# A change to a kernel

A Trainium2 kernel in raw Bass. Each change is traced through the code before it is run; then its result is given, and at the end why.

## The inputs

From the reference program:

~~~python
kernel_name = 'mk_hybrid_d2_jaxref_r8_e9b8e3'
~~~

The reference program's inputs, by name, type and shape:

~~~text
L0_attn_a_x: float32 [4, 1024, 128]
L0_attn_a_ln_gamma: float32 [128]
L0_attn_a_ln_beta: float32 [128]
L0_attn_a_W_up: float32 [128, 128]
L0_attn_a_b_up: float32 [128]
L0_attn_a_conv_w: float32 [64, 1, 3]
L0_attn_a_conv_b: float32 [64]
L0_attn_a_W_delta: float32 [64, 64]
L0_attn_a_b_delta: float32 [64]
L0_attn_a_W_B: float32 [64, 32]
L0_attn_a_W_C: float32 [64, 32]
L0_attn_a_A_log: float32 [64, 32]
L0_attn_a_D: float32 [64]
L0_attn_a_W_down: float32 [64, 128]
L0_attn_a_b_down: float32 [128]
L0_attn_b_W: float32 [128, 128]
L0_ffn_w_router: float32 [128]
L0_ffn_W_qkv: float32 [384, 128]
L0_ffn_W_out: float32 [128, 128]
L0_ffn_g1: float32 [128]
L0_ffn_g2: float32 [128]
L0_ffn_W1: float32 [341, 128]
L0_ffn_W2: float32 [341, 128]
L0_ffn_W3: float32 [128, 341]
L1_attn_a_WQ: float32 [128, 128]
L1_attn_a_WK: float32 [128, 128]
L1_attn_a_WV: float32 [128, 128]
L1_attn_a_WO: float32 [128, 128]
L1_attn_b_ln_g: float32 [128]
L1_attn_b_ln_b: float32 [128]
L1_attn_b_W_in: float32 [512, 128]
L1_attn_b_W_x: float32 [96, 256]
L1_attn_b_W_dt: float32 [256, 64]
L1_attn_b_b_dt: float32 [256]
L1_attn_b_W_out: float32 [128, 256]
L1_attn_b_conv_w: float32 [256, 1, 4]
L1_attn_b_conv_b: float32 [256]
L1_attn_b_A_log: float32 [256, 16]
L1_attn_b_D_param: float32 [256]
L1_attn_b_alpha: float32 [1]
L1_ffn_wqkv: float32 [2, 128, 1536]
L1_ffn_q_scale: float32 [2, 64]
L1_ffn_k_scale: float32 [2, 64]
L1_ffn_wo: float32 [2, 512, 128]
L1_ffn_ln_g: float32 [2, 128]
L1_ffn_ln_b: float32 [2, 128]
L1_ffn_w1: float32 [2, 128, 682]
L1_ffn_b1: float32 [2, 682]
L1_ffn_w2: float32 [2, 341, 128]
L1_ffn_b2: float32 [2, 128]
~~~

## The kernel

This version passes the check below. Parts that the changes do not touch are left out, as marked.

~~~python
from contextlib import ExitStack
import numpy as np
import concourse.bass as bass
from concourse import mybir
F32 = mybir.dt.float32
BF16 = mybir.dt.bfloat16
U32 = mybir.dt.uint32
ALU = mybir.AluOpType
ACT = mybir.ActivationFunctionType
AX_X = mybir.AxisListType.X
P = 128
D = 128
BATCH, SEQ = 4, 1024
TOK = BATCH * SEQ
TILES = TOK // P
# ... lines 16 to 21 left out
        self.sem, self.base = sem, 0
    def at(self, n):
        return self.base + n
# ... lines 25 to 28 left out
def layernorm(k, second_eps=None, pool_first=None, sp_first=None):
    nc = k.nc
    EPS = 1e-5
    X = k.X
    stats, moments, factor = (k.count(n) for n in ("ln_stats", "ln_moments", "ln_factor"))
    STEPS = 4 if second_eps is None else 9
    with ExitStack() as mem:
        def sb(name, shape):
            return mem.enter_context(nc.sbuf_tensor(k.name("ln_" + name), [P, TILES] + shape, F32))
        ST, MV = sb("stats", [6]), sb("moments", [2])
        VAR, RSTD, VAR2, RSTD2, LESS, SHIFT = (sb(n, []) for n in ("var", "rstd", "var2", "rstd2", "less", "shift"))
        block = mem.enter_context(nc.Block())
        def row(r, q):
            return r[:, TPB * q:TPB * (q + 1)]
        def tiles(q):
            return range(TPB * q, TPB * (q + 1))
        def of_act(t):
            return second_eps is None and t % 2 == 1
        @block.vector
        def _(dve):
            def aggregate(q):
                dve.wait_ge(stats.sem, stats.at(q + 1))
                for t in tiles(q):
                    mv = dve.bn_aggr(MV[:, t, :], ST[:, t, :])
                mv.then_inc(moments.sem, 1)
            for q in range(BATCH):
                for t in tiles(q):
                    st = dve.bn_stats(ST[:, t, :], X[:, t, :])
                st.then_inc(stats.sem, 1)
                if q:
                    aggregate(q - 1)
            aggregate(BATCH - 1)
            for q in range(BATCH):
                dve.wait_ge(factor.sem, factor.at(STEPS * q + 2))
                for t in tiles(q):
                    if not of_act(t):
                        dve.tensor_scalar(k.Zpad[:, k.zindex(t), :], X[:, t, :], MV[:, t, 0:1], RSTD[:, t:t + 1], ALU.subtract, ALU.mult)
        @block.sync
        def _(sp):
            if sp_first:
                sp_first(sp)
        @block.scalar
        def _(act):
            for q in range(BATCH):
                act.wait_ge(factor.sem, factor.at(STEPS * (q + 1)))
                for t in tiles(q):
                    if second_eps is not None:
                        act.activation(k.ZZ[:, t, :], X[:, t, :], ACT.Identity, scale=RSTD2[:, t:t + 1], bias=SHIFT[:, t:t + 1])
                    elif of_act(t):
                        act.activation(k.Zpad[:, k.zindex(t), :], X[:, t, :], ACT.Identity, scale=RSTD[:, t:t + 1], bias=SHIFT[:, t:t + 1])
        @block.gpsimd
        def _(pool):
            half = k.minus_half[:, 0:TPB]
            if pool_first:
                pool_first(pool)
            for q in range(BATCH):
                s = STEPS * q
                var = MV[:, TPB * q:TPB * (q + 1), 1]
                pool.wait_ge(moments.sem, moments.at(q + 1))
                pool.tensor_scalar(row(VAR, q), var, 1.0, EPS, ALU.mult, ALU.add).then_inc(factor.sem, 1)
                pool.wait_ge(factor.sem, factor.at(s + 1))
                pool.tensor_tensor(row(RSTD, q), row(VAR, q), half, ALU.pow).then_inc(factor.sem, 1)
                if second_eps is not None:
                    pool.wait_ge(factor.sem, factor.at(s + 2))
                    pool.tensor_tensor(row(VAR, q), var, row(RSTD, q), ALU.mult).then_inc(factor.sem, 1)
                    pool.wait_ge(factor.sem, factor.at(s + 3))
                    pool.tensor_tensor(row(VAR2, q), row(VAR, q), row(RSTD, q), ALU.mult).then_inc(factor.sem, 1)
                    pool.wait_ge(factor.sem, factor.at(s + 4))
                    pool.tensor_scalar(row(VAR, q), row(VAR2, q), 1.0, second_eps, ALU.mult, ALU.add).then_inc(factor.sem, 1)
                    pool.wait_ge(factor.sem, factor.at(s + 5))
                    pool.tensor_tensor(row(VAR2, q), row(VAR, q), half, ALU.pow).then_inc(factor.sem, 1)
                    pool.wait_ge(factor.sem, factor.at(s + 6))
                    pool.tensor_tensor(row(RSTD2, q), row(VAR2, q), row(RSTD, q), ALU.mult).then_inc(factor.sem, 1)
                pool.tensor_scalar(row(LESS, q), MV[:, TPB * q:TPB * (q + 1), 0], -1.0, 0.0, ALU.mult, ALU.add).then_inc(factor.sem, 1)
                pool.wait_ge(factor.sem, factor.at(s + STEPS - 1))
                pool.tensor_tensor(row(SHIFT, q), row(LESS, q), row(RSTD if second_eps is None else RSTD2, q), ALU.mult).then_inc(factor.sem, 1)
    for s in (stats, moments):
        s.passed(BATCH)
    factor.passed(STEPS * BATCH)
def scan(k, batches, halves_n, delta, du, parts, rows, stored, sel, a_col, fold, diag, u, out, gate, spare):
    nc = k.nc
    J, U = 16, 4
    M = fold.shape[1]
# ... lines 112 to 118 stand in the diff
    with ExitStack() as mem:
        b_lane = k.arena[4].rearrange("p (s t) -> p s t", t=SEQ)
# ... lines 121 to 126 stand in the diff
        def two(first):
            return k.psum[:, first * BANK:(first + 2) * BANK]
        def decay(s):
            return two(4 * (s % 2))
        def ahead(o, j, n):
            if isinstance(j, int) and j + n >= J:
                return (o + 1, j + n - J) if o + 1 < len(runs) else None
            return o, j + n
        def steps(eng, body, begin=None):
            for o in range(len(runs)):
                if begin:
                    begin(o)
                with eng.Fori(0, J // U - 2) as jj:
                    for s in range(U):
                        body(o, jj * U + s, s)
                for j in range(J - 2 * U, J):
                    body(o, j, j % U)
        @block.sync
        def _(sp):
            for s in credited:
                sp.sem_inc(s.sem, U)
            sp.wait_ge(*stored)
            def body(o, j, s):
                sp.wait_ge(input_up.sem, input_up.at(o * J + j - U + 1))
                for place, source in rows(runs[o][0], j):
                    sp.dma_start(b_lane[place, s % U, :], source).then_inc(lane_in[s % U].sem, 16)
            steps(sp, body)
        @block.tensor
        def _(pe):
            def spread_c(o, j):
                pe.wait_ge(weighted.sem, weighted.at(o * J + j))
                for c in range(2):
                    mm = pe.matmul(bank[2 + c], sel(j), parts(runs[o][0], c), start=True, stop=True)
                mm.then_inc(c_up.sem, 1)
            def begin(o):
                b, hf = runs[o]
                pe.wait_ge(y_taken.sem, y_taken.at(o))
                for c in range(2):
                    pe.matmul(bank[6 + c][0:M, :], diag(hf), u(b, hf, c), start=True, stop=False, skip_group_check=True)
            def body(o, j, s):
# ... lines 167 to 172 stand in the diff
                mm.then_inc(summed.sem, 1)
            spread_c(0, 0)
            steps(pe, body, begin)
        @block.scalar
        def _(act):
            def decay_of(o, j, s):
# ... lines 179 to 197 stand in the diff
            def scan_step(o, j, s):
                i = o * J + j
                dve.wait_ge(decay_up.sem, decay_up.at(i + 1))
                dve.wait_ge(input_up.sem, input_up.at(i + 1))
                dve.tensor_tensor_scan(state[s % U], decay(s), inputs[:, s % 2], 0.0, ALU.mult, ALU.add).then_inc(
                    scanned.sem, 1)
            def take(o):
                b, hf = runs[o]
                dve.wait_ge(summed.sem, summed.at((o + 1) * J))
                dve.tensor_tensor(out(b, hf), two(6)[0:M, :], gate(b, hf), ALU.mult).then_inc(y_taken.sem, 1)
            def body(o, j, s):
                i = o * J + j
# ... lines 210 to 223 stand in the diff
        s.passed(n * J // U * 16 * pieces)
def mamba_small(k):
    nc, w = k.nc, k.w
    DI, NS, KC = 64, 32, 3
    layernorm(k, second_eps=1e-5, sp_first=k.load_first)
    first_weights(k)
    A = k.arena
    FT = A[1]
    LEFT = k.arena_wide[:, 0:BATCH * (SEQ + KC - 1)].rearrange("p (b t) -> p b t", b=BATCH)
    R = A[3][0:DI].rearrange("p (b t) -> p b t", b=BATCH)
    DELTA = A[1].rearrange("p (b t) -> p b t", b=BATCH)
    U = A[0].rearrange("p (b t) -> p b t", b=BATCH)
    DU = A[2].rearrange("p (b t) -> p b t", b=BATCH)
    TMP = A[4].rearrange("p (s t) -> p s t", t=SEQ)
    PARTS = A[5].bitcast(BF16)[:, 0:BATCH * SEQ].rearrange("p (b t) -> p b t", b=BATCH)
    NPART = 3 * NS
    bank, psum = k.bank, k.psum
    def two(first):
        return psum[:, first * BANK:(first + 2) * BANK]
    names = ("turned", "normed", "left_up", "right_up", "left", "right", "conv", "u", "residual")
    turned, normed, left_up, right_up, left, right, conv, u_up, resid = cs = [k.count("m1_" + n) for n in names]
    mem = ExitStack()
    selt = mem.enter_context(nc.sbuf_tensor("m1_sel", [NPART, 16 * P], BF16))
    loaded, later = k.count("m1_sel_in"), k.count("later")
    with nc.Block() as block:
        @block.sync
        def _(sp):
            sp.dma_start(selt[:, :], k.dram["c_sel1"]).then_inc(loaded.sem, 16)
            k.load_later(sp, later)
            sp.wait_ge(loaded.sem, loaded.at(16))
        @block.tensor
        def _(pe):
            for b in range(BATCH):
                if b:
                    pe.wait_ge(normed.sem, normed.at(b))
                for j in range(TPB):
                    mm = pe.transpose(bank[j // 4][:, P * (j % 4):P * (j % 4 + 1)], k.ZZ[:, b * TPB + j, :], k.ident)
                mm.then_inc(turned.sem, 1)
                pe.wait_ge(normed.sem, normed.at(b + 1))
                if b:
                    pe.wait_ge(left.sem, left.at(b + 1))
                for c in range(2):
                    mm = pe.matmul(bank[2 + c], w["up_left2"], FT[:, b * SEQ + c * BANK:][:, 0:BANK], start=True, stop=True)
                mm.then_inc(left_up.sem, 1)
                if b:
                    pe.wait_ge(right.sem, right.at(b))
                for c in range(2):
                    mm = pe.matmul(bank[4 + c][0:DI, :], w["W_up"][:, DI:2 * DI], FT[:, b * SEQ + c * BANK:][:, 0:BANK],
                                   start=True, stop=True)
                mm.then_inc(right_up.sem, 1)
        @block.vector
        def _(dve):
            dve.memset(LEFT[:, :, 0:KC - 1], 0.0).then_inc(left.sem, 1)
            for b in range(BATCH):
                dve.wait_ge(turned.sem, turned.at(b + 1))
                dve.tensor_scalar(FT[:, b * SEQ:(b + 1) * SEQ], two(0), w["ln_gamma"], w["ln_beta"], ALU.mult,
                                  ALU.add).then_inc(normed.sem, 1)
                dve.wait_ge(left_up.sem, left_up.at(b + 1))
                dve.tensor_scalar(LEFT[:, b, KC - 1:], two(2), w["b_left2"], None, ALU.add).then_inc(left.sem, 1)
                dve.wait_ge(left.sem, left.at(b + 2))
                if b >= 2:
                    dve.wait_ge(u_up.sem, u_up.at(b - 1))
                acc = TMP[:, b % 2]
                dve.tensor_scalar(acc, LEFT[:, b, 0:SEQ], w["conv_w2"][:, 0:1], None, ALU.mult).then_inc(conv.sem, 1)
                for tap in range(1, KC):
                    dve.wait_ge(conv.sem, conv.at(KC * b + tap))
                    dve.scalar_tensor_tensor(out=acc, in0=LEFT[:, b, tap:tap + SEQ], scalar=w["conv_w2"][:, tap:tap + 1],
                                             in1=acc, op0=ALU.mult, op1=ALU.add).then_inc(conv.sem, 1)
        @block.scalar
        def _(act):
            for b in range(BATCH):
                act.wait_ge(right_up.sem, right_up.at(b + 1))
                act.activation(R[:, b, :], two(4)[0:DI, :], ACT.Silu, bias=w["b_right"]).then_inc(right.sem, 1)
                act.wait_ge(conv.sem, conv.at(KC * (b + 1)))
                act.activation(U[:, b, :], TMP[:, b % 2], ACT.Silu, bias=w["conv_b2"]).then_inc(u_up.sem, 1)
        @block.gpsimd
        def _(pool):
            bias = w["b_down_row"].unsqueeze(1).broadcast_to([P, TPB, D])
            for b in range(BATCH):
                pool.tensor_tensor(k.zpart(b), k.zpart(b), bias, ALU.add).then_inc(resid.sem, 1)
# ... lines 304 to 306 left out
    names = ("d_up", "b_up", "c_up", "soft", "d_taken", "first", "rest", "mid", "parts", "delta", "b_taken", "b_stored")
    d_up, b_up, c_up, soft, d_taken, first, rest, mid, done, delta_up, b_taken, b_stored = [k.count("m1p_" + n) for n in names]
    kept = nc.dram_tensor("scan_rows_small", (BATCH, NS, SEQ), F32).ap()
    ROWS = [k.zpart(b).rearrange("p j d -> p (j d)")[0:NS] for b in range(BATCH)]
    with nc.Block() as block:
# ... lines 312 to 318 left out
        def _(pe):
            for b in range(BATCH):
# ... lines 321 to 323 left out
                for c in range(2):
                    mm = pe.matmul(bank[c], w["delta2"], U[0:DI, b, c * BANK:(c + 1) * BANK], start=True, stop=True)
# ... lines 326 to 328 left out
                for c in range(2):
                    mm = pe.matmul(bank[2 + c][0:NS, :], w["bc3"][:, 0, 0:NS], U[0:DI, b, c * BANK:(c + 1) * BANK],
# ... lines 331 to 334 left out
                for c in range(2):
                    mm = pe.matmul(bank[4 + c][0:NPART, :], w["bc3"][:, 1, :], U[0:DI, b, c * BANK:(c + 1) * BANK],
                                   start=True, stop=True)
                mm.then_inc(c_up.sem, 1)
        @block.scalar
        def _(act):
            for b in range(BATCH):
# ... lines 342 to 345 left out
                act.activation(t, two(0), ACT.Abs, bias=w["b_delta2"]).then_inc(soft.sem, 1)
# ... lines 347 to 349 left out
                act.activation(ROWS[b], two(2)[0:NS, :], ACT.Copy).then_inc(b_taken.sem, 1)
                act.wait_ge(c_up.sem, c_up.at(b + 1))
                act.activation(PARTS[0:NPART, b, :], two(4)[0:NPART, :], ACT.Copy).then_inc(first.sem, 1)
# ... lines 353 to 358 left out
        def _(dve):
            for b in range(BATCH):
                dve.wait_ge(soft.sem, soft.at(3 * b + 1))
                dve.tensor_scalar(DELTA[:, b, :], two(0), w["b_delta2"], 0.0, ALU.add, ALU.max).then_inc(d_taken.sem, 1)
# ... lines 363 to 365 left out
                dve.tensor_tensor(TMP[0:NPART, 2 + b % 2, :], two(4)[0:NPART, :], PARTS[0:NPART, b, :],
# ... lines 367 to 374 left out
        def _(pool):
            for b in range(BATCH):
                pool.wait_ge(delta_up.sem, delta_up.at(b + 1))
                pool.tensor_tensor(DU[:, b, :], DELTA[:, b, :], U[:, b, :], ALU.mult)
    later_weights(k)
    scan(k, BATCH, 1, lambda b, hf: DELTA[:, b, :], lambda b, hf: DU[:, b, :],
# ... lines 381 to 385 left out
         lambda b, hf, c: U[:, b, c * BANK:(c + 1) * BANK], lambda b, hf: R[:, b, :], lambda b, hf: R[:, b, :],
         [k.zpart(b).rearrange("p j d -> p (j d)") for b in range(2)])
    mem.close()
    project_back(k, [R.rearrange("p b t -> p (b t)")], [w["W_down"]])
def project_back(k, sources, weights, batches=range(BATCH), scale=None):
    nc = k.nc
    up, added = k.count("back_up"), k.count("back_added")
# ... lines 393 to 417 left out
def mamba_large(k):
    nc, w, bank, psum = k.nc, k.w, k.bank, k.psum
# ... lines 420 to 425 left out
    turned, normed, resid = k.count("m7_turned"), k.count("m7_normed"), k.count("m7_residual")
# ... lines 427 to 446 left out
    U, DELTA, DU, R = (quad(k.arena[n]) for n in (0, 1, 2, 3))
# ... lines 448 to 452 left out
    stored = k.count("m7_stored")
    def two(first):
        return psum[:, first * BANK:(first + 2) * BANK]
    with ExitStack() as mem:
        selt = mem.enter_context(nc.sbuf_tensor("m7_sel", [NPART, NS * P], BF16))
        loaded = k.count("m7_sel_in")
# ... lines 459 to 463 left out
        for pair in range(BATCH // PAIR):
            channels(k, pair, two, FT, LEFT, U, R, TMP, HV, KC, PAIR)
            deltas(k, two, U, DELTA, DU, TMP, REST, PARTS, HV, PAIR, RANK, GAP, NPART, NS,
                   kept[pair * PAIR:(pair + 1) * PAIR], stored)
            scan(k, PAIR, HV, lambda b, hf: DELTA[:, hf, b, :], lambda b, hf: DU[:, hf, b, :],
# ... lines 469 to 472 left out
                 lambda hf: w["D7"][:, hf, :], lambda b, hf, c: U[:, hf, b, c * BANK:(c + 1) * BANK],
# ... lines 474 to 477 left out
def channels(k, pair, two, FT, LEFT, U, R, TMP, HV, KC, PAIR):
    nc, w, bank = k.nc, k.w, k.bank
    left_up, right_up, left, right, conv = cs = [k.count("m7c_" + n) for n in ("left_up", "right_up", "left", "right", "conv")]
    with nc.Block() as block:
# ... lines 482 to 494 left out
        def _(dve):
            dve.memset(LEFT[:, :, :, 0:KC - 1], 0.0).then_inc(left.sem, 1)
            for b in range(PAIR):
                for hf in range(HV):
                    n = b * HV + hf
                    dve.wait_ge(left_up.sem, left_up.at(n + 1))
                    dve.tensor_copy(LEFT[:, hf, b, KC - 1:], two(2 * hf)).then_inc(left.sem, 1)
# ... lines 502 to 509 left out
        def _(act):
            for b in range(PAIR):
                for hf in range(HV):
                    act.wait_ge(right_up.sem, right_up.at(b * HV + hf + 1))
                    act.activation(R[:, hf, b, :], two(4 + 2 * hf), ACT.Silu).then_inc(right.sem, 1)
                for hf in range(HV):
                    act.wait_ge(conv.sem, conv.at(KC * (b * HV + hf + 1)))
                    act.activation(U[:, hf, b, :], TMP[:, hf, b, :], ACT.Silu, bias=w["conv7_b"][:, hf:hf + 1])
# ... lines 518 to 521 left out
def deltas(k, two, U, DELTA, DU, TMP, REST, PARTS, HV, PAIR, RANK, GAP, NPART, NS, kept, stored):
    nc, w, bank = k.nc, k.w, k.bank
    names = ("t_up", "dt", "d_up", "b_up", "c_up", "size", "decay", "log", "d_taken", "first", "rest", "mid", "parts", "delta", "b_taken")
    (t_up, dt_in, d_up, b_up, c_up, size, decay, log, d_taken, first, rest, mid, done, delta_up,
     b_taken) = [k.count("m7d_" + n) for n in names]
    DT = REST[0:RANK, 2:2 + PAIR, :]
    ROWS = REST[0:NS, 4:4 + PAIR, :]
    with nc.Block() as block:
# ... lines 530 to 535 left out
        def _(pe):
            def part_b(b):
                if b:
                    pe.wait_ge(b_taken.sem, b_taken.at(b))
                for c in range(2):
                    for hf in range(HV):
                        mm = pe.matmul(bank[2 + c][0:NS, :], w["bc7"][:, 0, hf, 0:NS],
                                       U[:, hf, b, c * BANK:(c + 1) * BANK], start=hf == 0, stop=hf == HV - 1)
                mm.then_inc(b_up.sem, 1)
            def part_c(b):
                if b:
                    pe.wait_ge(rest.sem, rest.at(b))
                for c in range(2):
                    for hf in range(HV):
                        mm = pe.matmul(bank[4 + c][0:NPART, :], w["bc7"][:, 1, hf, :],
                                       U[:, hf, b, c * BANK:(c + 1) * BANK], start=hf == 0, stop=hf == HV - 1)
                mm.then_inc(c_up.sem, 1)
            for b in range(PAIR):
# ... lines 554 to 556 left out
                for c in range(2):
                    for hf in range(HV):
                        mm = pe.matmul(bank[c][0:RANK, :], w["w7_dtin"][:, hf, :], U[:, hf, b, c * BANK:(c + 1) * BANK],
# ... lines 560 to 573 left out
        def _(act):
            def take_b(b):
                act.wait_ge(b_up.sem, b_up.at(b + 1))
                act.activation(ROWS[:, b, :], two(2)[0:NS, :], ACT.Copy).then_inc(b_taken.sem, 1)
            def first_part(b):
                act.wait_ge(c_up.sem, c_up.at(b + 1))
                act.activation(PARTS[0:NPART, b, :], two(4)[0:NPART, :], ACT.Copy).then_inc(first.sem, 1)
# ... lines 581 to 584 left out
            for b in range(PAIR):
                take_b(b)
                for hf in range(HV):
                    act.wait_ge(d_up.sem, d_up.at(HV * b + hf + 1))
                    act.activation(TMP[:, hf, b, :], two(6 * hf), ACT.Abs, bias=w["b7_dt"][:, hf:hf + 1]).then_inc(size.sem, 1)
# ... lines 590 to 598 left out
        def _(dve):
            def take_dt(b):
                dve.wait_ge(t_up.sem, t_up.at(b + 1))
                dve.tensor_copy(DT[:, b, :], two(0)[0:RANK, :]).then_inc(dt_in.sem, 1)
            def leave(b):
                dve.wait_ge(first.sem, first.at(b + 1))
                dve.tensor_tensor(REST[0:NPART, b, :], two(4)[0:NPART, :], PARTS[0:NPART, b, :],
# ... lines 606 to 611 left out
            for b in range(PAIR):
                for hf in range(HV):
                    n = HV * b + hf
                    dve.wait_ge(size.sem, size.at(n + 1))
                    dve.tensor_scalar(DELTA[:, hf, b, :], two(6 * hf), w["b7_dt"][:, hf:hf + 1], 0.0, ALU.add,
# ... lines 617 to 627 left out
        def _(pool):
            for b in range(PAIR):
                for hf in range(HV):
                    pool.wait_ge(delta_up.sem, delta_up.at(HV * b + hf + 1))
                    pool.tensor_tensor(DU[:, hf, b, :], DELTA[:, hf, b, :], U[:, hf, b, :], ALU.mult)
    for s in (t_up, dt_in, b_up, c_up, b_taken, first, rest, mid, done):
# ... lines 634 to 643 left out
def turn_stream(k, into, stride, lead):
    nc, bank = k.nc, k.bank
    turned, taken = k.count("turned"), k.count("turned_taken")
    with nc.Block() as block:
# ... lines 648 to 653 left out
        def take(eng, copy, b):
            eng.wait_ge(turned.sem, turned.at(b + 1))
            copy(into[:, b * stride + lead:b * stride + lead + SEQ], k.psum[:, 2 * b * BANK:(2 * b + 2) * BANK])
# ... lines 657 to 661 left out
        def _(act):
            for b in range(1, BATCH, 2):
                take(act, act.copy, b)
    turned.passed(BATCH)
def band_attention(k):
    nc, w, bank = k.nc, k.w, k.bank
# ... lines 668 to 672 left out
    qw, q_up, scores, peak, probs, pt, pts, o_up, inverse, relu, added, cleared, resid = [k.count("band_" + n) for n in names]
    credited = (q_up, pts, relu, added, pt, o_up, inverse)
    with ExitStack() as mem:
        def sb(name, shape, dt=F32):
            return mem.enter_context(nc.sbuf_tensor("band_" + name, shape, dt))
# ... lines 678 to 681 left out
        with nc.Block() as block:
            @block.sync
            def _(sp):
                sp.dma_start(mask[:, :, :], k.dram["c_band"].rearrange("p (j c) -> p j c", j=TPB)).then_inc(cleared.sem, 16)
                for s in credited:
# ... lines 687 to 692 left out
        for s in credited:
# ... lines 694 to 704 left out
        with nc.Block() as block:
# ... lines 706 to 745 left out
            def _(act):
                def copy_q(i, s):
                    act.wait_ge(qw.sem, qw.at(i + 1))
                    act.copy(Q[:, s, :], bank[s][:, 0:P]).then_inc(q_up.sem, 1)
# ... lines 750 to 797 left out
def causal_attention(k):
    nc, w, bank = k.nc, k.w, k.bank
# ... lines 800 to 824 left out
    (qk_up, first, second, left, third, v_up, v_in, cleared, fed, s1_up, s1_free, s2_up, probs, pv, vs_in, o_in, sums_out,
     inverse, sums_in, peak, split, zeroed) = [k.count("causal_" + n) for n in names]
    written = [[k.count(f"causal_written{m}{b}") for b in range(BATCH)] for m in range(2)]
    loaded = [k.count(f"causal_loaded{s}") for s in range(SLOTS)]
    peaks_in = [k.count(f"causal_peaks_in{s}") for s in range(SLOTS)]
    with ExitStack() as mem:
        def sb(name, shape, dt=F32):
            return mem.enter_context(nc.sbuf_tensor("causal_" + name, shape, dt))
# ... lines 833 to 852 left out
        with nc.Block() as block:
# ... lines 854 to 912 left out
            def _(act):
                def part_two(i):
                    c, m = CH[i]
                    act.wait_ge(left.sem, left.at(i + 1))
                    act.copy(parts[c // 2 % 2][:, m, 1, (c % 2) * BANK:][:, 0:BANK], REST[:, i % 2, :]).then_inc(second.sem, 1)
                for i, (c, m) in enumerate(CH):
# ... lines 919 to 921 left out
                    act.copy(parts[c // 2 % 2][:, m, 0, (c % 2) * BANK:][:, 0:BANK], bank[i % 4]).then_inc(first.sem, 1)
# ... lines 923 to 945 left out
        second_units, after = [], {}
# ... lines 947 to 981 left out
        def rounds(eng, body):
            body(0, 0, False, 2, 0, 0)
            with eng.Fori(0, BATCH - 1) as b:
                for j in range(1, GROUPS + 1):
                    body(b * GROUPS + j, j % SLOTS, True, 2, b, j - 1)
            for r in range((BATCH - 1) * GROUPS + 1, ROUNDS):
                body(r, r % SLOTS, True, min(2, ROUNDS - 1 - r), BATCH - 1, r - 1 - (BATCH - 1) * GROUPS)
        with nc.Block() as block:
            @block.sync
            def _(sp):
# ... lines 992 to 1009 left out
                def body(r, s, before, more, b, g):
                    if before:
                        invert(r - 1)
                    if more:
                        maxima(r + 1, (s + 1) % SLOTS)
                    if not before:
                        sp.wait_ge(fed.sem, fed.at(1))
                        sp.dma_start(QK[PEAK:PEAK + PARTS, 3, 1, :], k.dram["c_ones"]).then_inc(loaded[3].sem, 16)
                        load_round(sp, 3, 3)
                    if before and (not isinstance(r, int) or r + 3 < ROUNDS):
                        sp.wait_ge(s2_up.sem, s2_up.at(r * N2))
                        load_round(sp, r + 3, (s + 3) % SLOTS)
                rounds(sp, body)
                invert(ROUNDS - 1)
            @block.gpsimd
            def _(pool):
                def split_maxima(r, n, s, count):
                    pool.wait_ge(s1_free.sem, s1_free.at(n + 1))
                    if count is not None:
                        pool.wait_ge(*count)
# ... lines 1030 to 1046 left out
                def body(r, s, before, more, b, g):
                    steps = ring_steps(before, more)
                    start = ring_start(r) if before else SHORT + LEAD
                    values(r)
                    if before and (not isinstance(r, int) or r + 3 < ROUNDS):
                        pool.wait_ge(s2_up.sem, s2_up.at(r * N2))
                        pool.wait_ge(vs_in.sem, vs_in.at(r + 1))
                        pool.sem_inc(fed.sem, 1)
                        pool.memset(QK[PEAK:PEAK + PARTS, (s + 3) % SLOTS, 0, :], 0.0).then_inc(zeroed.sem, 1)
                        pool.wait_ge(zeroed.sem, zeroed.at(r))
                    else:
                        pool.wait_ge(vs_in.sem, vs_in.at(r + 1))
                    if more:
                        turn = b + 1 + (1 if s == 0 and before else 0)
                        split_maxima(r + 1, start + steps.index(("turn", 0)), s, (peaks_in[s].sem, peaks_in[s].at(turn * 16 * PARTS)))
                rounds(pool, body)
            @block.tensor
            def _(pe):
# ... lines 1065 to 1139 left out
                def body(r, s, before, more, b, g):
                    steps = ring_steps(before, more)
                    start = ring_start(r) if before else SHORT + LEAD
                    fill = b + 1 + (1 if s == 0 and before else 0)
                    pe.wait_ge(peaks_in[s].sem, peaks_in[s].at(fill * 16 * PARTS))
                    done, spent = 0, 0
                    for kind, at, half, cost in items:
                        if kind == "second":
                            second(at, r, s)
                        elif at < TPB - 2:
                            values(at, half, r)
                        elif before:
                            values(at, half, r - 1)
                        spent += cost
                        goal = len(steps) * spent // whole if more else len(steps) * max(0, spent - start_of_end) // (whole - start_of_end)
                        while done < goal:
                            if steps[done] == soon[0]:
                                feed(r + 2, (s + 2) % SLOTS, b + 1 + (1 if s + 2 >= SLOTS or (s == 0 and before) else 0))
                            ring_step(steps[done], start + done, r, s, g)
                            done += 1
                rounds(pe, body)
# ... lines 1161 to 1165 left out
            def _(act):
                def outputs(r):
# ... lines 1168 to 1170 left out
                    act.copy(OT, k.psum[:, 6 * BANK:8 * BANK]).then_inc(o_in.sem, 1)
                def body(r, s, before, more, b, g):
                    for i, (kt, heads, size) in enumerate(second_units):
                        act.wait_ge(s2_up.sem, s2_up.at(r * N2 + i + 1))
                        if i == 0 or kt and after[kt - 1] == i:
                            act.wait_ge(pv.sem, pv.at(r * TPB + kt - 1))
                        base = (2 + 2 * (i % 2)) * BANK
                        if size > BANK:
                            place, into = k.psum[:, base + kt * P:base + 2 * BANK], PT[:, kt % 2, heads[0], kt * P:SEQ]
                        else:
                            stride = 2 * BANK // len(heads) if size > P else P
                            place = k.psum[:, base:base + len(heads) * stride].rearrange("p (h t) -> p h t", t=stride)[:, :, stride - size:]
                            into = PT[:, kt % 2, heads[0]:heads[0] + len(heads), kt * P:SEQ]
                        act.activation(into, place, ACT.Exp, scale=SCALE).then_inc(probs.sem, 1)
                        if i == 2 and before:
                            outputs(r - 1)
                rounds(act, body)
                outputs(ROUNDS - 1)
            @block.vector
            def _(dve):
# ... lines 1191 to 1217 left out
                def body(r, s, before, more, b, g):
                    start = ring_start(r) if before else SHORT + LEAD
                    for n, step in enumerate(ring_steps(before, more)):
                        if before and n == (INVERSE_AT if more else 0):
                            invert(r - 1)
                        ring_step(step, start + n, r, b, g)
                rounds(dve, body)
# ... lines 1225 to 1242 left out
def local_tables(k, sp):
    d, loaded = k.dram, k.count("local_tables")
# ... lines 1245 to 1261 left out
def local_attention(k, depth):
    nc, bank, psum = k.nc, k.bank, k.psum
# ... lines 1264 to 1266 left out
    A = k.arena
# ... lines 1268 to 1270 left out
    (zs_in, ht_up, ht_in, qkv_up, raw_in, v_in, sq_in, ss_in, ab_in, rn_in, rot, tr_up, qkt, kt_in, s_up, peak, probs, pt_up, pt_a, pt_b,
     pv_up, o_in, ot_in, y_up, added, ready, ready2, held) = [k.count("local_" + n) for n in names]
# ... lines 1273 to 1295 left out
    credited = (ht_in, v_in, qkt, kt_in, added, ot_in, pt_a, pt_b, ht_up, tr_up, rot, ab_in, s_up, pv_up, probs, pt_up, o_in, y_up,
                raw_in, ss_in, sq_in, zs_in, qkv_up, rn_in)
    CREDIT = RING = 4
    with nc.Block() as block:
        @block.sync
        def _(sp):
            for s in credited:
# ... lines 1303 to 1318 left out
    for s in credited:
# ... lines 1320 to 1333 left out
    with nc.Block() as block:
# ... lines 1335 to 1429 left out
        def _(act):
            def copy_h(i, s):
                act.wait_ge(ht_up.sem, ht_up.at(i + 1))
                act.wait_ge(qkv_up.sem, qkv_up.at(i - 1))
                act.copy(HT[:, s, :], bank[7][:, 0:P]).then_inc(ht_in.sem, 1)
            def take(i, s):
                act.wait_ge(qkv_up.sem, qkv_up.at(i + 1))
                act.wait_ge(ab_in.sem, ab_in.at(i - 1))
                act.copy(RAW[:, s, :], psum[:, 0:2 * BANK]).then_inc(raw_in.sem, 1)
            def take_v(i):
                act.wait_ge(pv_up.sem, pv_up.at(i - 2))
                act.sem_inc(held.sem, 1)
                act.copy(V[:, i % 4, :], bank[2]).then_inc(v_in.sem, 1)
# ... lines 1443 to 1446 left out
            def copy_k(i, s):
# ... lines 1448 to 1450 left out
                act.copy(KT[:, s, :, WIN:], keys)
                act.copy(KT[:, 1 - s, :, 0:WIN], keys[:, :, P - WIN:P]).then_inc(kt_in.sem, 1)
# ... lines 1453 to 1467 left out
            def step(i, s4, ahead, before):
# ... lines 1469 to 1476 left out
                act.copy(PT[:, 0:4].rearrange("p r n t -> p (r n t)"), psum[:, 3 * BANK:5 * BANK]).then_inc(pt_a.sem, 1)
# ... lines 1478 to 1482 left out
                act.copy(PT[:, 4:8].rearrange("p r n t -> p (r n t)"), psum[:, 5 * BANK:7 * BANK]).then_inc(pt_b.sem, 1)
# ... lines 1484 to 1619 left out
def gated_units(k, depth):
    nc, bank, w = k.nc, k.bank, k.layers[depth]
# ... lines 1622 to 1627 left out
    A = k.arena
# ... lines 1629 to 1638 left out
    h_up, stats, moments, rstd, hn, t_up, hnt, ag_up, gelu, prod, y_up, added, held = [k.count("units_" + n) for n in names]
    credited = (hn, hnt, prod, gelu, y_up, added, t_up, ag_up, h_up, rstd, moments, stats)
    CREDIT = 8
    for s in credited:
# ... lines 1643 to 1652 left out
    with nc.Block() as block:
        @block.sync
        def _(sp):
            for s in credited:
# ... lines 1657 to 1776 left out
def routed_ffn(k):
    nc, w, bank, psum = k.nc, k.w, k.bank, k.psum
# ... lines 1779 to 1787 left out
    A = k.arena
# ... lines 1789 to 1798 left out
    at = [0]
# ... lines 1800 to 1819 left out
    c = {n: k.count("route_" + n) for n in names}
# ... lines 1821 to 1825 left out
    with nc.Block() as block:
# ... lines 1827 to 1926 left out
        def _(act):
            wait(act, "routed", 1)
            inc(act.copy(SCORE[:, 0, :], psum[0:BATCH, 0:SEQ]), "score")
            for t in range(T):
                wait(act, "hott_up", t + 1)
                inc(act.copy(HOTT[:, t].rearrange("p j r -> p (j r)"), psum[:, (4 + 2 * t) * BANK:(6 + 2 * t) * BANK]), "hott")
# ... lines 1933 to 1938 left out
            inc(act.copy(KT, bank[4][:, 0:N]), "qk")
            wait(act, "v_up", 1)
            inc(act.copy(V.rearrange("p b d -> p (b d)"), bank[5][0:CAP, :]), "v")
# ... lines 1942 to 1945 left out
            for b in range(BATCH):
                wait(act, "pt_up", b + 1)
                first = 4 + 2 * (b % 2)
                inc(act.copy(PT[:, b].rearrange("p c r -> p (c r)"), psum[0:CAP, first * BANK:(first + 2) * BANK]), "pt")
# ... lines 1950 to 2041 left out
def load(k):
    nc, d, w = k.nc, k.dram, k.w
    loads = []
    def keep(name, shape, *pairs, dt=F32):
        t = k.mem.enter_context(nc.sbuf_tensor("w_" + name, list(shape), dt))
# ... lines 2047 to 2088 left out
    loaded = k.count("loaded")
# ... lines 2090 to 2111 left out
    if 1 not in STAGES:
        later = k.count("later")
# ... lines 2114 to 2120 left out
def first_weights(k):
    nc, w = k.nc, k.w
    a_exp = k.count("a_exp")
# ... lines 2124 to 2133 left out
def later_weights(k):
    nc, w = k.nc, k.w
    if 7 in STAGES:
        a_exp = k.count("a7_exp")
# ... lines 2138 to 2148 left out
def store(k):
    stored = k.count("stored")
# ... lines 2151 to 2160 left out
def keep_later(k, keep, loads, col):
# ... lines 2162 to 2164 left out
    at = [0]
# ... lines 2166 to 2225 left out
    if {6, 8} & set(STAGES):
        HID = d["L1_ffn_w2"].shape[1]
        k.layers = [{}, {}]
        k.layers_in = Count(k.mem.enter_context(k.nc.semaphore("layers_in")))
# ... lines 2230 to 2236 left out
def turn_weights(k):
    nc, w = k.nc, k.w
    up, out, clear = k.count("turn_up"), k.count("turn_out"), k.count("turn_clear")
# ... lines 2240 to 2269 left out
def more_constants(c, f32, bf16, eye):
    row = np.arange(96)
    state = np.where(row % 32 < 16, row % 32, -1)
    c["c_sel7"] = bf16(np.repeat(state[:, None] == np.arange(16)[None], P, axis=1))
    more_constants_attention(c, bf16)
def more_constants_attention(c, bf16):
# ... lines 2276 to 2300 left out
    c["c_rope"] = rope.astype(f32).reshape(2, 2, TPB, P, HD).transpose(3, 2, 0, 1, 4).reshape(P, -1).copy()
# ... lines 2302 to 2309 left out
def build(nc, dram, out):
# ... lines 2311 to 2313 left out
    with ExitStack() as mem:
        k.mem = mem
        def count(name):
            if name not in counts:
                sem = free.pop() if free else mem.enter_context(nc.semaphore(name))
                counts[name] = Count(sem)
            return counts[name]
# ... lines 2321 to 2338 left out
        def name(base):
            made[0] += 1
            return f"{base}_{made[0]}"
        k.count, k.name = count, name
        X = mem.enter_context(nc.sbuf_tensor("X", [P, TILES, D], F32))
        Zpad = mem.enter_context(nc.sbuf_tensor("Z", [P, TILES + BATCH + 1, D], F32))
# ... lines 2345 to 2348 left out
        big = mem.enter_context(nc.sbuf_tensor("arena", [P, 6 * TOK + 16], F32))
# ... lines 2350 to 2352 left out
        k.arena6 = mem.enter_context(nc.sbuf_tensor("arena6", [P, 6 * SEQ], F32))[:, :]
        k.ZZ = k.arena[0].rearrange("p (t d) -> p t d", d=D)
        psum = mem.enter_context(nc.psum_tensor("psum", [P, 8 * BANK], F32))
        k.psum = psum[:, :]
        k.bank = [psum[:, i * BANK:(i + 1) * BANK] for i in range(8)]
# ... lines 2358 to 2396 left out
~~~

## The check

Each version is built for the chip and then run in the instruction-level simulator with its race detector on. The run must end, and the outputs must be finite and agree with the reference within bounds. A version can fail by a data race, a semaphore race, a deadlock, NaN or inf, wrong values, a read of memory that it has not written, or a refusal by the build. The simulator fills memory that was never written with NaN and refuses most reads of bytes that still belong to an earlier tile. The race detector takes semaphore waits and drains, with what follows from them, as order. Queue order serves between TensorE's matmuls and transposes, except in the row-tile case below; on another engine it does not order a compute instruction's write after an earlier compute instruction's read, whatever the distance. It also counts as data races, when nothing orders them, two engines on one PSUM bank and 32-partition quadrant, reads included; two matmuls from different row tiles of one tiling mode into one bank and quadrant; and two Pool instructions in which different Q7 cores both read or both write the same 16 partitions, the cores being counted from each operand's start partition. A wait on an engine's compute instruction covers its earlier compute instructions. Most reads of SBUF or PSUM bytes last written under another tensor's name are refused, padding included.

## Change 1, to the kernel above

~~~diff
--- before.py
+++ after.py
@@ -112,7 +112,9 @@
     c_up, decay_up, input_up, scanned, weighted, summed, y_taken = [
         k.count("scan_" + n) for n in ("c_up", "decay_up", "input_up", "scanned", "weighted", "summed", "y_taken")]
     lane_in = [k.count(f"scan_lane_in{s}") for s in range(U)]
-    credited = (input_up, scanned, weighted, summed, y_taken)
+    c_kept, weighted_rest = k.count("scan_c_kept"), k.count("scan_weighted_rest")
+    credited = (input_up, scanned, weighted, weighted_rest, c_kept, summed, y_taken)
+    MAIN = 3 * SEQ // 4
     for s in credited:
         s.passed(U)
     runs = [(b, hf) for b in range(batches) for hf in range(halves_n)]
@@ -121,6 +123,7 @@
         ring2 = k.arena6.rearrange("p (r s t) -> p r s t", r=3, t=SEQ)
         inputs, weight = ring2[:, 0], ring2[:, 2]
         state = [ring2[:, 1, 0], ring2[:, 1, 1]] + spare
+        c_rest = mem.enter_context(nc.sbuf_tensor(k.name("scan_c_rest"), [P, 2, SEQ - MAIN], F32))
         bank = k.bank
         pieces = len(rows(0, 0))
         block = mem.enter_context(nc.Block())
@@ -167,6 +170,7 @@
                 pe.wait_ge(weighted.sem, weighted.at(o * J + j + 1))
                 if ahead(o, j, 1):
                     spread_c(*ahead(o, j, 1))
+                pe.wait_ge(weighted_rest.sem, weighted_rest.at(o * J + j + 1))
                 for c in range(2):
                     mm = pe.matmul(bank[6 + c][0:M, :], fold, weight[:, s % 2, c * BANK:(c + 1) * BANK], start=False,
                                    stop=isinstance(j, int) and j == J - 1, skip_group_check=True)
@@ -179,19 +183,37 @@
                 b, hf = runs[o]
                 act.wait_ge(scanned.sem, scanned.at(o * J + j - 1))
                 act.activation(decay(s), delta(b, hf), ACT.Exp, scale=a_col(hf, j)).then_inc(decay_up.sem, 1)
+            def keep_c(o, j, s):
+                act.wait_ge(c_up.sem, c_up.at(o * J + j + 1))
+                act.wait_ge(weighted_rest.sem, weighted_rest.at(o * J + j - 1))
+                act.copy(c_rest[:, s % 2], two(2)[:, MAIN:SEQ]).then_inc(c_kept.sem, 1)
             def body(o, j, s):
                 if ahead(o, j, 2):
                     decay_of(*ahead(o, j, 2), s)
+                keep_c(o, j, s)
             for j in range(2):
                 decay_of(0, j, j)
             steps(act, body)
         @block.gpsimd
         def _(pool):
-            def body(o, j, s):
+            def weigh_rest(o, j, s):
+                i = o * J + j
+                pool.wait_ge(scanned.sem, scanned.at(i + 1))
+                pool.wait_ge(c_kept.sem, c_kept.at(i + 1))
+                pool.wait_ge(summed.sem, summed.at(i - 1))
+                pool.tensor_tensor(weight[:, s % 2, MAIN:SEQ], state[s % U][:, MAIN:SEQ], c_rest[:, s % 2], ALU.mult).then_inc(
+                    weighted_rest.sem, 1)
+            def product(o, j, s):
                 i = o * J + j
                 pool.wait_ge(lane_in[s % U].sem, lane_in[s % U].at((i - s % U + U) * (16 * pieces // U)))
                 pool.wait_ge(scanned.sem, scanned.at(i - 1))
                 pool.tensor_tensor(inputs[:, s % 2], b_lane[:, s % U], du(*runs[o]), ALU.mult).then_inc(input_up.sem, 1)
+            def body(o, j, s):
+                if ahead(o, j, 2):
+                    product(*ahead(o, j, 2), s + 2)
+                weigh_rest(o, j, s)
+            for j in range(2):
+                product(0, j, j)
             steps(pool, body)
         @block.vector
         def _(dve):
@@ -210,14 +232,15 @@
                 if ahead(o, j, 1):
                     scan_step(*ahead(o, j, 1), s + 1)
                 dve.wait_ge(scanned.sem, scanned.at(i + 1))
-                dve.wait_ge(c_up.sem, c_up.at(i + 1))
+                dve.wait_ge(c_kept.sem, c_kept.at(i + 1))
                 dve.wait_ge(summed.sem, summed.at(i - 1))
-                dve.tensor_tensor(weight[:, s % 2], state[s % U], two(2), ALU.mult).then_inc(weighted.sem, 1)
+                dve.tensor_tensor(weight[:, s % 2, 0:MAIN], state[s % U][:, 0:MAIN], two(2)[:, 0:MAIN], ALU.mult).then_inc(
+                    weighted.sem, 1)
             scan_step(0, 0, 0)
             steps(dve, body, lambda o: take(o - 1) if o else None)
             take(len(runs) - 1)
     n = len(runs)
-    for s in (c_up, decay_up, input_up, scanned, weighted, summed):
+    for s in (c_up, decay_up, input_up, scanned, weighted, weighted_rest, c_kept, summed):
         s.passed(n * J)
     y_taken.passed(n)
     for s in lane_in:
~~~

### Trace

1. The hunks in order.
- Hunk 1 adds counts `c_kept`, `weighted_rest`, puts both in `credited`, and sets `MAIN = 3 * SEQ // 4` = 768.
- Hunk 2 allocates `c_rest`, SBUF, [128, 2, 256] fp32.
- Hunk 3 adds a TensorE wait on `weighted_rest` at i + 1 before the fold matmuls into banks 6 and 7 (i = o * J + j).
- Hunk 4 adds ScalarE `keep_c`, a copy of `two(2)[:, 768:1024]` into `c_rest[:, s % 2]`. It renames the Pool body `product`, runs it two trips ahead, and adds `weigh_rest` on columns 768:1024 of `weight`.
- Hunk 5 makes the VectorE multiply wait on `c_kept` in place of `c_up` and narrows it to columns 0:768.
- Hunk 6 adds both new counts to the `passed(n * J)` list.

2. Counts. `s.passed(U)` moves the base by 4 and `sp.sem_inc(s.sem, U)` supplies it, so `at(m)` means m real increments and `weighted_rest.at(-1)` is a value of at least 3. Both new counts get one increment per trip, n * J in all, which matches hunk 6. The credit loop runs over `credited`, so both are supplied.

3. Space and legality. `c_rest` is 2 × 256 × 4 = 2048 bytes per partition. The SBUF total cannot be formed, since the weight allocations are left out. `two(2)` is banks 2 and 3; columns 768:1024 are the upper half of bank 3. The Trainium skill, page "PSUM — Partial Sum Buffer", bars GpSimd from PSUM; `weigh_rest` reads `state` and `c_rest` and writes `weight`, all SBUF, all from partition 0.

4. Bank 3 is now read by two engines. The same page states that two readers on one bank and quadrant collide. Does ScalarE's copy i overlap VectorE's multiply i? `dve.wait_ge(c_kept.sem, c_kept.at(i + 1))` puts the multiply after the copy. Copy i + 1 waits `c_up.at(i + 2)`, raised by `spread_c` of trip i + 1, which waits `weighted.at(i + 1)`, the multiply i. The chain is spread i, copy i, multiply i, spread i + 1, so TensorE's overwrite of banks 2 and 3 also follows both reads. The removed wait on `c_up` is implied by `act.wait_ge(c_up.sem, c_up.at(o * J + j + 1))`.

5. `c_rest` ring. Copy i writes slot i % 2 and waits `weighted_rest.at(i - 1)`, which covers `weigh_rest` 0 to i − 2, the last reader of that slot. Trips 0 and 1 pass on credit and write fresh slots. `weigh_rest` i reads only after `c_kept.at(i + 1)`, so no unwritten bytes are read.

6. `weight` ring. `weigh_rest` i waits `summed.at(i - 1)`, the fold matmuls of trip i − 2, which read slot i % 2. The matmuls of trip i wait `weighted.at(i + 1)` and `weighted_rest.at(i + 1)`. VectorE writes 0:768 and Pool 768:1024, disjoint and together all 1024 columns.

7. `product` moved ahead. It is called with `s + 2`: slot (s + 2) % 2 of `inputs`, lane (s + 2) % 4. In the `Fori` body j reaches at most 7, so j + 2 ≤ 9 stays in the run. For s = 2, j = 2: the index is 4, lane 0, and (4 − 0 + 4) × 4 × pieces = 32 × pieces, the second fill of lane 0. For j = 14 and 15 `ahead` gives (o + 1, 0) and (o + 1, 1), with s + 2 = 4, 5, lanes 0, 1; in the last run it gives None. The prologue covers trips 0, 1, so each product is issued once and in order. `scanned.at(i - 1)` still guards the `inputs` slot.

8. `state` ring has a new reader on Pool. Scan i writes `state[i % 4]`; the earlier reader is `weigh_rest` i − 4. Does anything order them? Scan i waits `input_up.at(i + 1)`, product i. Pool order is product 0, product 1, product 2, weigh 0, product 3, weigh 1, product 4, and so on: product i is issued in body i − 2, after `weigh_rest` i − 3 and i − 4. The check states that a wait on an engine's compute instruction covers its earlier compute instructions. For i = 4: product 4 follows weigh 0 and weigh 1, so the rewrite of slot 0 is ordered. The read after write is closed by `pool.wait_ge(scanned.sem, scanned.at(i + 1))`.

9. Pool neighbours. `product` touches `inputs`, `b_lane`, `du`; `weigh_rest` touches `weight`, `state`, `c_rest`. All span 128 partitions from 0, so each Q7 core keeps its own 16 partitions. The same-slot rewrite `weigh_rest` i after i − 2 is ordered through `summed.at(i - 1)`, whose matmuls waited on `weighted_rest.at(i - 1)`.

10. Can the new waits close a cycle? First trips: decay 0, 1 and product 0, 1 run on credit and on their lanes. Scan 0 runs. ScalarE body 0 runs decay 2 after `scanned.at(1)`, then copy 0 after `spread_c(0, 0)`. VectorE body 0 runs scan 1, then multiply 0 after copy 0. Pool body 0 runs product 2 after `scanned.at(1)`, then weigh 0. TensorE runs spread 1, then fold 0. In general, ScalarE body i needs scan i, spread i and weigh i − 2. VectorE body i needs decay and product i + 1, both issued at the head of bodies i − 1 with only scan i − 1 and a lane needed. Pool's product i + 2 needs lane i + 2, whose DMA waits `input_up.at(i − 1)`, long met. Every edge points to an earlier trip or earlier in the chain.

11. Run boundary, o = 0 to 1. TensorE body 15 runs spread 16, then fold 15 after weigh 15, which needs scan 15, copy 15, fold 13, and product 17 before it, needing scan 15 and lane 17. `begin(1)` waits `y_taken.at(1)`; `take(0)` waits `summed.at(16)` after VectorE body 15, whose scan 16 needs decay 16 and product 16 from bodies 14. Nothing there depends on `begin(1)`. ScalarE copy 16 needs spread 16, already issued.

12. Semaphore races. Each new count has one compute engine as incrementer, plus the credit from the sync engine. A wait at `at(i + 1)` needs 4 + i + 1; is it reachable without the credit? Without the credit, `keep_c` 0 cannot pass `weighted_rest.at(-1)`, and `weigh_rest` 0 depends on `c_kept.at(1)`. The `c_kept` credit is itself needed: copies 0 onward cannot pass trip 0 until the multiply runs, so at most one real increment precedes it. The credit therefore lies before every `at(i + 1)` wait is met. The lines that refill `free`, from which `count` takes semaphores, and any register limit in `Fori` are left out.

13. Weighing. No race, cycle or unwritten read follows from the printed lines, and the product is the same fp32 multiply split by columns. The riskiest new access is ScalarE's read of bank 3 beside VectorE's, closed by `dve.wait_ge(c_kept.sem, c_kept.at(i + 1))`; next is the `state` rewrite, closed by the wait on `input_up`. The open points are the 2048 added bytes and build limits. The version is expected to pass.

Verdict before the run: it passes the check (chance of passing: 80 in 100).

### Result

The version passed the check. It also gave the right result on a Trainium2 chip.

## Why change 1 passed

A near version failed with a data race:

~~~text
PsumBankConflict: PSUM bank conflict (core 0): DVE READ(psum) and the earlier Activation READ(psum) both use PSUM bank 3, partitions 0-31, and nothing orders them: the earlier instruction is Activation instruction #73 and engine DVE is only synchronized with Activation instructions through #72.
Prior Instruction I-1954 : ACT TensorCopy wait:S[scan_weighted_rest]>=3 out=[dt.float32@scan_c_rest_9_set:[[512, 128], [1, 256]]] in=[dt.float32@psum_set+1792:[[4096, 128], [1, 256]]]  update:S[scan_c_kept]++1
[cut]
~~~

From that version to this one:

~~~diff
--- before.py
+++ after.py
@@ -159,5 +159,4 @@
             def spread_c(o, j):
                 pe.wait_ge(weighted.sem, weighted.at(o * J + j))
-                pe.wait_ge(c_kept.sem, c_kept.at(o * J + j))
                 for c in range(2):
                     mm = pe.matmul(bank[2 + c], sel(j), parts(runs[o][0], c), start=True, stop=True)
@@ -190,11 +189,9 @@
                 act.copy(c_rest[:, s % 2], two(2)[:, MAIN:SEQ]).then_inc(c_kept.sem, 1)
             def body(o, j, s):
-                if ahead(o, j, 1):
-                    keep_c(*ahead(o, j, 1), s + 1)
                 if ahead(o, j, 2):
                     decay_of(*ahead(o, j, 2), s)
+                keep_c(o, j, s)
             for j in range(2):
                 decay_of(0, j, j)
-            keep_c(0, 0, 0)
             steps(act, body)
         @block.gpsimd
@@ -236,5 +233,5 @@
                     scan_step(*ahead(o, j, 1), s + 1)
                 dve.wait_ge(scanned.sem, scanned.at(i + 1))
-                dve.wait_ge(c_up.sem, c_up.at(i + 1))
+                dve.wait_ge(c_kept.sem, c_kept.at(i + 1))
                 dve.wait_ge(summed.sem, summed.at(i - 1))
                 dve.tensor_tensor(weight[:, s % 2, 0:MAIN], state[s % U][:, 0:MAIN], two(2)[:, 0:MAIN], ALU.mult).then_inc(
~~~

The weak place is PSUM bank 3. ScalarE's `keep_c` reads `two(2)[:, MAIN:SEQ]`, elements 1792 to 2047, and VectorE's multiply reads `two(2)[:, 0:MAIN]`, elements 1024 to 1791, of which 1536 to 1791 also lie in bank 3. The columns are disjoint, yet the Trainium skill, page "PSUM — Partial Sum Buffer", states that two engines on one bank and quadrant collide, two readers included. The message agrees with it.

The line that keeps this right is `dve.wait_ge(c_kept.sem, c_kept.at(i + 1))`. It puts the multiply after the copy. The next copy waits on `c_up`, which follows `weighted`, so the two reads alternate. The same chain lets `spread_c` do without its own wait on `c_kept`.

In the near version VectorE waited on `c_up.at(i + 1)`. At trip 0 both engines were then released by the same `spread_c`, with nothing between them. The message names the ScalarE side: I-1954 reads `psum_set+1792`, 256 columns, into `scan_c_rest_9_set`, with `scan_weighted_rest` >= 3. That is `at(-1)` on a base of 4, so `keep_c(0, 0, 0)`. It is Activation instruction #73, and VectorE was synchronized only through #72. The VectorE read is not printed; it is likely the trip 0 multiply.

The trace in hindsight. The forecast was right. Step 4 decided it: it found both readers on bank 3 and closed the conflict with the wait on `c_kept`, the line the near version lacked.

Step 12 holds a loose remark: "copies 0 onward cannot pass trip 0 until the multiply runs". Copy 0 needs no multiply; copy 1 is the first held back, through `c_up.at(2)`. Its count of one real increment stands. Step 1 miscounts the hunks: the diff has five, and the narrowed VectorE multiply and the `passed(n * J)` list, which steps 1 and 2 call hunk 6, both stand in the fifth.

Steps 3 and 12 left the SBUF total, the semaphore supply and `Fori` limits open on left-out lines. The build accepted the 2048 added bytes and both new counts, and the chip run gave the right result.

To carry over. When a PSUM read is split by columns between ScalarE and VectorE, map each column range to its bank; if both touch one bank and quadrant, look for a wait that chains one read after the other, since a shared wait on the matmul orders neither.
